# A change to a kernel

A Trainium2 kernel in raw Bass. Each change is traced through the code before it is run; then its result is given, and at the end why.

## The inputs

From the reference program:

~~~python
kernel_name = 'mk_gnn_resnorm_d4_gnn_r32_5a6bf7'
~~~

The reference program's inputs, by name, type and shape:

~~~text
x: float32 [3125, 128]
src: int32 [100000]
dst: int32 [100000]
edge_attr_64: float32 [100000, 64]
edge_type_32: int32 [100000]
edge_type_500: int32 [100000]
L0_gnn_rel_embedding: float32 [500, 128]
L0_gnn_W_e1: float32 [128, 384]
L0_gnn_W_e2: float32 [1, 128]
L1_gnn_Wq: float32 [128, 128]
L1_gnn_bq: float32 [128]
L1_gnn_Wk: float32 [128, 128]
L1_gnn_bk: float32 [128]
L1_gnn_Wv: float32 [128, 128]
L1_gnn_bv: float32 [128]
L1_gnn_We: float32 [64, 128]
L1_gnn_Wskip: float32 [128, 128]
L1_gnn_bskip: float32 [128]
L1_gnn_g1: float32 [128]
L1_gnn_b1: float32 [128]
L1_gnn_g2: float32 [128]
L1_gnn_b2: float32 [128]
L1_gnn_Wf1: float32 [128, 512]
L1_gnn_bf1: float32 [512]
L1_gnn_Wf2: float32 [512, 128]
L1_gnn_bf2: float32 [128]
L2_gnn_W_r: float32 [32, 128, 128]
L2_gnn_Wq_w: float32 [128, 128]
L2_gnn_Wq_b: float32 [128]
L2_gnn_Wk_w: float32 [384, 128]
L2_gnn_Wk_b: float32 [128]
L2_gnn_rule_emb: float32 [100, 128]
L2_gnn_bias: float32 [128]
L2_gnn_ln_gamma: float32 [128]
L2_gnn_ln_beta: float32 [128]
L2_gnn_rule_ids: int32 [4]
L3_gnn_W1_l: float32 [128, 128]
L3_gnn_W1_r: float32 [128, 128]
L3_gnn_att1: float32 [4, 32]
L3_gnn_b1: float32 [128]
L3_gnn_W2_l: float32 [128, 128]
L3_gnn_W2_r: float32 [128, 128]
L3_gnn_att2: float32 [4, 32]
L3_gnn_b2: float32 [128]
~~~

## The kernel

This version passes the check below. Parts that the changes do not touch are left out, as marked.

~~~python
import concourse.bass as bass
from concourse import mybir
from contextlib import ExitStack, contextmanager
F32, BF16 = mybir.dt.float32, mybir.dt.bfloat16
I32, U32, U16, U8 = mybir.dt.int32, mybir.dt.uint32, mybir.dt.uint16, mybir.dt.uint8
ALU = mybir.AluOpType
ACT = mybir.ActivationFunctionType
AX = mybir.AxisListType
ENG = mybir.EngineType
P = 128
N, E, D = 3125, 100000, 128
NT = (N + P - 1) // P
NPAD = NT * P
NLAST = N - (NT - 1) * P
RELS, TYPES = 500, 32
ED = 64
ROWS = 125
ECOL, NCOL = E // ROWS, N // ROWS
ACOL = ECOL + NCOL
ALL = E + N
U = 4
C = 16
HD = 8
G = -(-(ALL // P + NT) // C)
SEQ = G * P
BOTH = 4 * NT
# ... lines 27 to 32 stand in the diff
STEPS = C // U
# ... lines 34 to 38 left out
class Count:
    def __init__(self, sem):
        self.sem, self.n = sem, 0
# ... lines 42 to 44 left out
    def wait(self, eng):
        eng.wait_ge(self.sem, self.n)
    def link(self, eng, ins):
        self.inc(ins)
        self.wait(eng)
class Marks:
    pass
class Step:
# ... lines 53 to 57 left out
    def wait(self, eng):
        eng.wait_ge(self.count.sem, self.i * self.per + (self.count.n + self.k))
    def link(self, eng, ins):
        self.inc(ins)
        self.wait(eng)
    def wait_for(self, eng, k):
        eng.wait_ge(self.count.sem, self.i * self.per + (self.count.n + k))
# ... lines 65 to 72 left out
def gnn_kernel(nc, A, out):
    ctx = ExitStack()
    with ctx:
        nc_dram = lambda name, shape, dt=F32: nc.dram_tensor("scr_" + name, shape, dt, kind="Internal")
# ... lines 77 to 82 stand in the diff
            def rows_moved(self, n):
                return moved[:n]
            def __call__(self, name):
                self.counts.append(Count(self.stack.enter_context(nc.semaphore(name))))
# ... lines 87 to 93 left out
                    def _(sp):
                        for c in self.counts:
                            sp.sem_clear(c.sem)
                self.stack.close()
        d_dst = nc_dram("tab_dst", [NPAD, W0])
        d_kv = nc_dram("tab_kv", [NPAD, 2 * D])
# ... lines 100 to 105 stand in the diff
        ident = sb("ident", [P, P])
# ... lines 107 to 113 left out
        eid_i = sb("eid_i", [P, LIST_COLS], U32)
# ... lines 115 to 119 left out
        sbt = sb("sbt", [1, EG * C + U], I32)
# ... lines 121 to 124 left out
        XT = sb("xt", [P, SEQ])
        FW = sb("fw", [P, SEQ])
# ... lines 127 to 131 left out
        def over(buf, at, shape, dt=F32, parts=P):
# ... lines 133 to 146 left out
        at = Marks()
        def constants():
            sem = Phase()
            s_x, s_p, s_v = sem("c_x"), sem("c_pool"), sem("c_vec")
            with sem.block() as block:
# ... lines 152 to 183 left out
                def _(sp):
                    sp.wait_ge(s_v.sem, 1)
                    s_x.inc(sp.dma_start(X[:, 0:NT - 1, :],
# ... lines 187 to 192 stand in the diff
        SK, SW = over(LAF, 0, [COLS]), over(LAF, COLS, [COLS])
        SBUCKETS = over(LAF, 2 * COLS, [COLS], BF16)
        SJUNK = over(LAF, 2 * COLS + COLS // 2, [COLS], BF16)
        SIGNED = over(LAF, 3 * COLS, [BOTH + 1])
# ... lines 197 to 214 left out
        def records():
            sem = Phase()
            s_l, s_v, s_a, s_pe, s_p = sem("r_l"), sem("r_v"), sem("r_a"), sem("r_pe"), sem("r_p")
            dst, kind, src, rel = (over(FW, i * ECOL, [ECOL], I32, ROWS) for i in range(4))
# ... lines 219 to 226 left out
            with sem.block() as block:
                @block.sync
                def _(sp):
                    for t, name in ((dst, "dst"), (kind, "edge_type_32"), (src, "src"), (rel, "edge_type_500")):
                        s_l.inc(sp.dma_start(t, A[name].rearrange("(p c) -> p c", p=ROWS)), 16)
                @block.gpsimd
                def _(pool):
                    s_p.inc(pool.iota(node, [[1, NCOL]], base=0, channel_multiplier=NCOL))
                    s_p.inc(pool.iota(own, [[64, NCOL]], base=TYPES, channel_multiplier=64 * NCOL))
                    s_p.inc(pool.iota(eid[:, 0:ECOL], [[1, ECOL]], base=0, channel_multiplier=ECOL))
                    s_p.inc(pool.iota(number, [[0, 1]], base=0, channel_multiplier=1, allow_small_or_imprecise_dtypes=True))
                    s_p.inc(pool.iota(ENDS[:, 0:NT], [[64 * P, NT]], base=64 * (P - NIL) - 1, channel_multiplier=0,
                                      allow_small_or_imprecise_dtypes=True))
                    s_p.inc(pool.iota(LEVELS, [[-1, BOTH]], base=0, channel_multiplier=0, allow_small_or_imprecise_dtypes=True))
# ... lines 241 to 285 left out
                def _(act):
                    act.wait_ge(s_v.sem, at.buckets)
                    for d in range(half):
                        if d:
                            act.wait_ge(s_a.sem, d)
                        s_a.inc(act.activation(junk[1], buckets, ACT.Sign, bias=LEVELS[:, d:d + 1],
                                               accum_out=signed[:, d + 1:d + 2]))
                @block.tensor
                def _(pe):
                    pe.wait_ge(s_v.sem, at.counted)
                    add_counts(pe, s_pe, NT)
        def records_by_src():
            sem = Phase()
            s_v, s_pe, s_p = sem("rs_v"), sem("rs_pe"), sem("rs_p")
            with sem.block() as block:
                @block.gpsimd
                def _(pool):
                    s_p.inc(pool.iota(ENDS, [[2 * P, BOTH]], base=2 * P - 1 - NILS, channel_multiplier=0,
                                      allow_small_or_imprecise_dtypes=True))
                @block.vector
                def _(dve):
# ... lines 307 to 311 left out
                    fill_up(dve, s_v, SK, float(NILS), BOTH)
                    s_v.wait(dve)
                    s_v.inc(dve.tensor_scalar(KA, SK, signs[:, 0:1], None, ALU.mult))
                @block.tensor
# ... lines 316 to 322 stand in the diff
            steps = [(k, j) for k in range(1, 18) for j in range(k - 1, -1, -1)]
            last = len(steps) - 1
# ... lines 325 to 342 left out
            with sem.block() as block:
                @block.vector
                def _(dve):
                    for s, (k, j) in enumerate(steps):
# ... lines 347 to 355 left out
                        if s:
                            dve.wait_ge(s_v.sem, at.keys)
# ... lines 358 to 386 left out
                def _(pe):
                    for s in range(len(steps)):
                        if turned(s):
                            for b, t, n in ((bank(s), (KA, KB)[s % 2], key_done[s]), (bank(s) + 2, (WA, WB)[s % 2], word_done[s - 1])):
                                pe.wait_ge(s_v.sem, n)
# ... lines 392 to 398 stand in the diff
            s_v, s_pe, s_p, s_c = sem(tag + "_v"), sem(tag + "_pe"), sem(tag + "_p"), sem(tag + "_c")
            cum, found = over(XT, 6440, [n]), FOUND[:, 0:n]
            tile_no, tiles = over(XT, 6410, [8], F32, Q), over(XT, 6420, [8], F32, Q)
            begun = over(XT, 2048, [8, n], F32, Q)
            flat = over(XT, 5000, [tiles_n], I32, 1)
            rec = over(FW, 0, [tiles_n, 2])
            to = rec.rearrange("p (q b) w -> p w b q", b=8)
            with sem.block() as block:
# ... lines 407 to 412 stand in the diff
                    v.inc(dve.memset(into[:, :], 0))
                    if n == BOTH:
# ... lines 415 to 437 left out
                def _(act):
                    for h in range(2):
                        act.wait_ge(s_pe.sem, h + 3)
                        s_c.inc(act.activation(to[:, 0, h * 4:(h + 1) * 4, :],
                                               PS[:, 6 + h, 0:4 * Q].rearrange("p (b q) -> p b q", b=4), ACT.Copy))
                @block.tensor
                def _(pe):
# ... lines 445 to 449 left out
                    pe.wait_ge(s_v.sem, at.placed)
# ... lines 451 to 458 left out
        def source_list(rec):
# ... lines 460 to 464 left out
            with sem.block() as block:
                @block.vector
                def _(dve):
                    s_v.inc(dve.tensor_copy(keyi, rec[:, :, 0]))
                    s_v.link(dve, dve.tensor_scalar(reli, word, P - 1, None, ALU.bitwise_and))
                    s_v.inc(dve.tensor_scalar(SDST[:, 0:EG * C].bitcast(I32), word, 9, 4095, ALU.logical_shift_right, ALU.bitwise_and))
                    s_v.link(dve, dve.tensor_scalar(keyi, keyi, 2 * P - 1, None, ALU.bitwise_and))
# ... lines 472 to 477 stand in the diff
            kind = over(XT, 0, [G * C], I32)
            pad = over(XT, G * C, [G * C])
            key = rec[:, :, 0]
            word = rec.bitcast(I32)[:, :, 1]
# ... lines 482 to 495 left out
        PLACE = sb("place", [P, 2, 2 * P])
        def turn(tag, src, dst):
# ... lines 498 to 501 left out
            with sem.block() as block:
                @block.vector
                def _(dve):
                    for h in range(2):
                        dve.sem_inc(s_here[h].sem, 1)
                    with dve.Fori(0, G // 4) as i:
                        for h in range(2):
                            dve.wait_ge(s_turned[h].sem, i + 1)
                            dve.tensor_copy(PLACE[:, h, :], src[:, bass.ds((i * 4 + 2 * h) * P, 2 * P)])\
                                .then_inc(s_here[h].sem, 1)
                @block.tensor
                def _(pe):
                    for h in range(2):
                        pe.sem_inc(s_turned[h].sem, 1)
# ... lines 516 to 523 left out
                def _(act):
                    for h in range(2):
                        act.sem_inc(s_copied[h].sem, 1)
                    with act.Fori(0, G // 4) as i:
                        for h in range(2):
# ... lines 529 to 535 stand in the diff
            keyi = over(FW, G * C, [G, C], I32)
            rep = over(TT, 0, [G, C, HD])
            by_group = rec.rearrange("p c g w -> p w g c")
            gc = lambda t: t[:, 0:G * C].rearrange("p (g c) -> p g c", c=C)
            with sem.block() as block:
                @block.vector
                def _(dve):
# ... lines 543 to 558 left out
                    s_v.link(dve, dve.tensor_copy(keyi, by_group[:, 0]))
# ... lines 560 to 565 stand in the diff
            with sem.block() as block:
                @block.tensor
                def _(pe):
                    pe.matmul(PS[:, 2, 0:1], up8[:, :], LAF[:, SEQ - 1:SEQ], start=True, stop=True)
                    pe.matmul(PS[:, 2, 1:2], down8[:, :], LAF[:, 0:1], start=True, stop=True).then_inc(s_pe.sem, 1)
                @block.vector
                def _(dve):
# ... lines 573 to 578 left out
                    s_v.inc(dve.tensor_reduce(whole[:, 1:2], flag[:, 1:SEQ + 1], AX.X, ALU.min))
        WCAT = over(TT, 0, [512])
        BIAS = over(TT, 512, [512], F32, 1)
        XT5 = over(TT, 1024, [5, P])
# ... lines 583 to 589 stand in the diff
            s_here, s_stored = sem(tag + "_here"), sem(tag + "_stored")
            turns, whole = NT // 5, 16 * len(sends)
            qt = QT[:, 0:NT * keep].rearrange("p (t q) -> p t q", q=keep)
            with sem.block() as block:
                @block.tensor
                def _(pe):
                    def turn_tile(j):
                        pe.transpose(PS[:, j % 2, 0:P], FIVE[:, j, :], ident[:, :]).then_inc(s_t.sem, 1)
                    with pe.Fori(0, turns) as i:
                        pe.wait_ge(s_here.sem, i + 1)
                        turn_tile(0)
                        for j in range(5):
# ... lines 602 to 605 left out
                            m = pe.matmul(PS[:, 2 + j, 0:width], XT5[:, j, :], WCAT[:, 0:width], start=True, stop=not bias)
# ... lines 607 to 612 stand in the diff
                    with act.Fori(0, turns) as i:
                        act.wait_ge(s_t.sem, i * 5 + 1)
                        act.activation(FIVE, src[:, bass.ds(i * 5, 5), :], ACT.Copy).then_inc(s_here.sem, 1)
# ... lines 616 to 619 left out
                def _(dve):
                    dve.sem_inc(s_v.sem, 5)
                    dve.sem_inc(s_stored.sem, 5)
                    with dve.Fori(0, turns) as i:
                        for j in range(5):
                            dve.wait_ge(s_pe.sem, i * 5 + j + 1)
                            at = bass.ds(i * 5 + j, 1)
# ... lines 627 to 634 left out
                def _(sp):
                    base = sends[0][0]
                    with sp.Fori(0, turns) as i:
# ... lines 638 to 647 left out
                        for j in range(5):
                            sp.wait_ge(s_st[j].sem, i * whole + whole)
                            sp.sem_inc(s_stored.sem, 1)
        class Norms:
# ... lines 652 to 669 left out
            def roots(self, act):
                for n in self.asked:
                    act.wait_ge(self.s_v.sem, n)
# ... lines 673 to 683 stand in the diff
        ATT = over(FW, 2048, [2, U, P], F32, ED)
        SUM = over(FW, 3072, [2, U, D])
        PROD = over(FW, 4096, [2, U, D])
        VOUT = over(TT, 0, [T, U, D])
# ... lines 688 to 695 left out
        def ask(dve, idx, rows, at):
            return dve.tensor_copy(idx, rows[:, bass.ds(at, U)])
        def gather(pool, idx, table, ring, s_land):
            for j in range(U):
                pool.indirect_dma_start(out=ring[:, j, :], out_offset=None, in_=table,
                                        in_offset=bass.IndirectOffsetOnAxis(ap=idx[:, j:j + 1], axis=0))\
                    .then_inc(s_land.sem, 16)
        def tiles_of(eng, which, table, at, n=C, top=NT - 1):
            _, tiles = nc.values_load_multi_w_load_instructions(
                table[0:1, bass.ds(at, n)], engines=(which,), min_val=0, max_val=top,
                skip_runtime_bounds_check_because="the sort writes tile numbers below NT")
            return tiles
        def scores(tag, kind, table, width, qw):
# ... lines 709 to 722 stand in the diff
            def qps(b):
# ... lines 724 to 726 left out
            with sem.block() as block:
                @block.gpsimd
                def _(pool):
                    with pool.Fori(0, G) as i:
                        for k in range(T):
                            if not mha:
                                pool.wait_ge(s_stored.sem, i * T + k + 1)
# ... lines 734 to 746 stand in the diff
                    for b in range(2):
                        one_hot(dve, OH16[:, b, :, :], dl, b * U).then_inc(s_oh.sem, 1)
                    with dve.Fori(0, G) as i:
                        t = Step(s_v, i, T * ops)
                        for k in range(T):
# ... lines 752 to 754 left out
                            dve.wait_ge(s_land[k].sem, i * landed + (s_land[k].n + landed))
# ... lines 756 to 788 left out
                def _(pe):
# ... lines 790 to 804 left out
                    with pe.Fori(0, G) as i:
                        tiles = tiles_of(pe, ENG.PE, bt, i * C + U)
# ... lines 807 to 814 stand in the diff
                            pe.wait_ge(s_ohc.sem, i * T + k + 2)
# ... lines 816 to 826 left out
                def _(act):
                    def copy_one_hots(b):
                        act.activation(OHT[:, b, :, :], turned(b), ACT.Copy).then_inc(s_ohc.sem, 1)
# ... lines 830 to 845 stand in the diff
                        sp.wait_ge(s_spill[k].sem, i * 16 + 16)
                        sp.sem_inc(s_stored.sem, 1)
                    sp.sem_inc(s_stored.sem, T)
                    with sp.Fori(0, G) as i:
                        for k in range(T):
                            if mha:
                                sp.wait_ge(s_v.sem, i * (T * ops) + k * ops + 1)
                            else:
                                sp.wait_ge(s_land[k].sem, i * landed + (s_land[k].n + landed))
                            rows = VOUT[:, k, :, :] if mha else RING[:, k, :, 0:D]
                            sp.dma_start(d_spill[bass.ds(i, 1), :, k * U:(k + 1) * U, :]
                                         .rearrange("g p c d -> (g p) c d"), rows).then_inc(s_spill[k].sem, 16)
# ... lines 858 to 868 left out
        def softmax(tag, flag, whole, divide, scale=1.0):
# ... lines 870 to 874 left out
            with sem.block() as block:
                @block.vector
                def _(dve):
                    v = s_v
                    def ask(what):
                        stages.append((v.n, what))
                        dve.wait_ge(s_pe.sem, len(stages))
# ... lines 882 to 937 left out
                def _(act):
                    act.wait_ge(s_v.sem, at.shifted)
                    act.activation(XT[:, :], XT[:, :], ACT.Exp, scale=scale).then_inc(s_a.sem, 1)
# ... lines 941 to 944 left out
        def aggregate(tag, labels, heads, add, eps=0.0):
            sem = Phase()
            s_v, s_sum = sem(tag + "_v"), sem(tag + "_sum")
            s_land = [sem(f"{tag}_land{k}") for k in range(T)]
            s_end = sem(tag + "_end")
            W = D + heads
            landed = 16
# ... lines 952 to 965 left out
            with sem.block() as block:
                @block.vector
                def _(dve):
                    def build(t, i, k):
                        dve.wait_ge(s_land[k].sem, i * landed + (s_land[k].n + landed))
# ... lines 971 to 979 left out
                    def turn_of(i, last):
# ... lines 981 to 999 left out
                    for k in range(2):
                        build(s_v, 0, k)
                        s_v.wait(dve)
                        dve.sem_inc(s_v.sem, U)
# ... lines 1004 to 1012 left out
                    rows = total[:, :, 0:D]
# ... lines 1014 to 1034 left out
                def _(pool):
                    for k in range(T):
                        distance(pool, hot(k), labels, k * U).then_inc(s_dist.sem, 1)
                    with pool.Fori(1, G) as i:
                        for k in range(T):
                            pool.wait_ge(s_sum.sem, i * T + (k + 1 - T))
                            distance(pool, hot(k), labels, i * C + k * U).then_inc(s_dist.sem, 1)
                @block.scalar
                def _(act):
                    act.sem_inc(s_sq.sem, 1)
# ... lines 1045 to 1056 left out
                def _(sp):
                    def load(i, k):
                        sp.dma_start(VIN[:, k, :, :], d_spill[bass.ds(i, 1), :, k * U:(k + 1) * U, :]
                                     .rearrange("g p c d -> (g p) c d")).then_inc(s_land[k].sem, 16)
# ... lines 1061 to 1066 left out
            for k in range(T):
                s_land[k].n += landed * G
# ... lines 1069 to 1075 stand in the diff
            REL = over(FW, 512, [4, D], F32, ROWS)
# ... lines 1077 to 1080 left out
            with sem.block() as block:
                @block.sync
                def _(sp):
# ... lines 1084 to 1089 stand in the diff
                    for a in range(3):
# ... lines 1091 to 1100 left out
                def _(dve):
# ... lines 1102 to 1111 left out
                    s_v.inc(dve.tensor_copy(WREL[:, D:D + 1], PS[:, 1, 1:2]))
# ... lines 1113 to 1120 stand in the diff
            s_v, s_pe, s_a = sem("l0r_v"), sem("l0r_pe"), sem("l0r_a")
            whole = NT * P
            with sem.block() as block:
                @block.vector
                def _(dve):
                    s_v.inc(dve.tensor_tensor(each, bc(ident[:, :], 1, NT), bc(QT0[:, :, D], 2, P), ALU.mult))
                @block.tensor
                def _(pe):
                    pe.wait_ge(s_v.sem, 1)
# ... lines 1130 to 1135 stand in the diff
                        a, z = b * 512, min(whole, b * 512 + 512)
                        act.wait_ge(s_pe.sem, b + 1)
                        s_a.inc(act.activation(flat(ALPHAS)[:, a:z], PS[:, b, 0:z - a], ACT.Copy))
        def layer0_edges(tag):
# ... lines 1140 to 1149 left out
            s_gate = sem(tag + "_gate")
            s_land = sem.rows_moved(T)
            landed = 16 * U
# ... lines 1153 to 1155 left out
            turned = lambda k: PS[:, 4 + k % 2, 0:256].bitcast(BF16)
# ... lines 1157 to 1167 stand in the diff
                        for j in range(U):
                            ins = dve.tensor_scalar(ONE[:, k, j, :], iota16[:, :], rdl[:, bass.ds(at + j, 1)], None, ALU.is_equal)
# ... lines 1170 to 1174 left out
                    for k in range(T - 1):
                        ask(dve, I1[:, k, :], SDST, k * U).then_inc(s_done.sem, 1)
# ... lines 1177 to 1181 left out
                    dve.sem_inc(s_v.sem, per)
                    s_v.n += per
                    with dve.Fori(0, EG) as i:
                        tiles = tiles_of(dve, ENG.DVE, sbt, i * C, C + U)
                        t = Step(s_v, i, T * per)
                        for k in range(T):
# ... lines 1188 to 1194 left out
                            dve.wait_ge(s_land[k].sem, i * landed + (s_land[k].n + landed))
# ... lines 1196 to 1201 left out
                            ask(dve, I1[:, (k - 1) % T, :], SDST, i * C + (k + 3) * U).then_inc(s_done.sem, 1)
# ... lines 1203 to 1208 left out
                    dve.wait_ge(s_sum.sem, EG * T + 1)
# ... lines 1210 to 1245 left out
                def _(act):
# ... lines 1247 to 1252 left out
                    with act.Fori(0, EG) as i:
                        for k in range(T):
                            act.wait_ge(s_v.sem, i * (T * per) + (base + k * per + 4))
                            act.activation(SC[:, k, 2, :], SC[:, k, 1, :], ACT.Exp, scale=-1.0).then_inc(s_w.sem, 1)
                            act.wait_ge(s_t.sem, i * T + k + 3)
# ... lines 1258 to 1264 stand in the diff
            S, Z = over(TT, 4200, [NT]), over(TT, 4232, [NT])
            own = over(FW, 0, [NT, D])
            with sem.block() as block:
                @block.vector
                def _(dve):
# ... lines 1270 to 1276 left out
                    v.link(dve, dve.tensor_tensor(own, own, ACC[:, :, 0:D], ALU.add))
# ... lines 1278 to 1287 stand in the diff
            with sem.block() as block:
                @block.sync
                def _(sp):
                    for n, w in enumerate(names):
                        s_l.inc(sp.dma_start(WCAT[:, n * D:(n + 1) * D], A["L1_gnn_W" + w][:, :]), 16)
                        s_l.inc(sp.dma_start(BIAS[:, n * D:(n + 1) * D], row_of("L1_gnn_b" + w)), 16)
                    s_l.wait(sp)
                @block.vector
                def _(dve):
# ... lines 1297 to 1303 stand in the diff
            with sem.block() as block:
                @block.sync
                def _(sp):
                    s_l.inc(sp.dma_start(WE, A["L1_gnn_We"][:, :]), 16)
                    s_l.wait(sp)
# ... lines 1309 to 1314 left out
                def _(dve):
                    s_v.link(dve, dve.tensor_scalar(off, dlm[:, 0:G * C].rearrange("p (g c) -> p g c", c=C),
                                                    NEG, -BIG, ALU.is_ge, ALU.mult))
                    s_v.inc(dve.tensor_tensor(LA[:, :, :, :], LA[:, :, :, :], bc(off, 3, HD), ALU.add))
# ... lines 1319 to 1343 left out
                def _(dve):
                    dve.wait_ge(s_l.sem, 128)
                    norms.norm(dve, H, over(FW, 0, [NT, D]), RWS[:, 0, :], RWS[:, 1, :])
                @block.scalar
                def _(act):
                    norms.roots(act)
# ... lines 1350 to 1354 left out
            with sem.block() as block:
                @block.gpsimd
                def _(pool):
                    pool.sem_inc(s_t.sem, 1)
                    with pool.Fori(0, NT // 5) as i:
                        pool.wait_ge(s_t.sem, i * 5 + 1)
                        pool.tensor_copy(hin, H[:, bass.ds(i * 5, 5), :]).then_inc(s_here.sem, 1)
                @block.tensor
                def _(pe):
# ... lines 1364 to 1370 left out
                    pe.sem_inc(s_add.sem, 1)
# ... lines 1372 to 1383 left out
                def _(act):
                    with act.Fori(0, NT // 5) as i:
                        for j in range(5):
                            act.wait_ge(s_up.sem, i * 5 + j + 1)
                            for c in range(4):
                                act.activation(gT[:, j, c, :], PS[:, 1 + j, c * P:(c + 1) * P], ACT.Gelu, bias=BF1[:, c:c + 1])\
                                   .then_inc(s_g.sem, 1)
                @block.vector
                def _(dve):
# ... lines 1393 to 1395 left out
                    with dve.Fori(0, NT // 5) as i:
                        turned(i, 0)
                        for j in range(5):
# ... lines 1399 to 1401 left out
                            at = bass.ds(i * 5 + j, 1)
                            dve.tensor_tensor(HID[:, at, :], H[:, at, :], PS[:, 6:7, 0:D], ALU.add).then_inc(s_add.sem, 1)
# ... lines 1404 to 1408 left out
                def _(dve):
                    norms.norm(dve, HID, over(FW, 0, [NT, D]), RWS[:, 2, :], RWS[:, 3, :])
                    s_v.link(dve, dve.tensor_tensor(X[:, :, :], X[:, :, :], HID, ALU.add))
                    norms.norm(dve, X[:, :, :], over(FW, 0, [NT, D]))
                @block.scalar
                def _(act):
                    norms.roots(act)
        def layer2():
# ... lines 1417 to 1424 left out
            RID = over(FW, 660, [1], U32, 4)
# ... lines 1426 to 1430 left out
            with sem.block() as block:
# ... lines 1432 to 1442 left out
                def _(pool):
                    pool.wait_ge(s_id.sem, 16)
                    pool.indirect_dma_start(out=RULE, out_offset=None, in_=A["L2_gnn_rule_emb"][:, :],
                                            in_offset=bass.IndirectOffsetOnAxis(ap=RID, axis=0)).then_inc(s_r.sem, 16)
                    s_r.n += 16
                    s_r.wait(pool)
# ... lines 1449 to 1484 left out
            with sem.block() as block:
                @block.gpsimd
                def _(pool):
                    with pool.Fori(0, NT) as i:
                        pool.wait_ge(s_t.sem, i + 1)
                        pool.tensor_copy(xin, X[:, bass.ds(i, 1), :]).then_inc(s_here.sem, 1)
                @block.tensor
                def _(pe):
                    pe.sem_inc(s_t.sem, 1)
# ... lines 1494 to 1501 left out
                def copies(eng, copy, h):
                    eng.sem_inc(s_c[h].sem, 2)
                    with eng.Fori(0, NT) as i:
                        if h == 1:
                            eng.wait_ge(s_t.sem, i + 2)
                            copy(xT, PS[:, 4, 0:P]).then_inc(s_tc.sem, 1)
                        for n in range(h, 8, 2):
                            m = n // 4
                            eng.wait_ge(s_stored.sem, i * 2 + m + 1)
                            eng.wait_ge(s_pe.sem, i * 8 + n + 1)
                            copy(stages[m][:, n % 4, :], PS[:, n % 2 + 2 * (n // 2 % 2), :]).then_inc(s_c[h].sem, 1)
                @block.vector
                def _(dve):
                    copies(dve, dve.tensor_copy, 0)
                @block.scalar
                def _(act):
                    copies(act, lambda o, i: act.activation(o, i, ACT.Copy), 1)
                @block.sync
                def _(sp):
                    sp.sem_inc(s_stored.sem, 2)
                    with sp.Fori(0, NT) as i:
# ... lines 1523 to 1527 left out
                        for m in range(2):
                            sp.wait_ge(s_st[m].sem, i * 16 + 16)
                            sp.sem_inc(s_stored.sem, 1)
# ... lines 1531 to 1540 left out
                def _(dve):
                    al = ALPHA.rearrange("p (g c) -> p g c", c=C)
                    s_v.link(dve, dve.tensor_reduce(al, LA[:, :, :, 0:4], AX.X, ALU.add))
                    s_v.inc(dve.tensor_scalar(al, al, 0.25, None, ALU.mult))
# ... lines 1545 to 1551 left out
                def _(sp):
                    for n, w in enumerate(("bias", "ln_gamma", "ln_beta")):
                        s_l.inc(sp.dma_start(ROW2[:, n, :], rows_of("L2_gnn_" + w)), 16)
                @block.vector
                def _(dve):
                    dve.wait_ge(s_l.sem, 48)
                    s_v.link(dve, dve.tensor_tensor(H, H, bc(ROW2[:, 0, :], 1, NT), ALU.add))
                    norms.norm(dve, H, over(FW, 0, [NT, D]), ROW2[:, 1, :], ROW2[:, 2, :])
                    s_v.link(dve, dve.tensor_scalar(H, H, 0.0, None, ALU.max))
                    s_v.link(dve, dve.tensor_tensor(X[:, :, :], X[:, :, :], H, ALU.add))
                    norms.norm(dve, X[:, :, :], over(FW, 0, [NT, D]))
                @block.scalar
                def _(act):
                    norms.roots(act)
        def gatv2(n, src, final):
# ... lines 1567 to 1571 left out
                def _(sp):
                    s_l.inc(sp.dma_start(WCAT[:, 0:D], A[f"L3_gnn_W{n}_r"][:, :]), 16)
                    s_l.inc(sp.dma_start(WCAT[:, D:2 * D], A[f"L3_gnn_W{n}_l"][:, :]), 16)
                    s_l.inc(sp.dma_start(ATTW, A[f"L3_gnn_att{n}"].rearrange("h c -> (h c)").rearrange("(a m) -> a m", a=1)
                                         .to_broadcast([P, D])), 16)
                    s_l.wait(sp)
# ... lines 1578 to 1588 left out
            with sem.block() as block:
                @block.sync
                def _(sp):
                    s_l.inc(sp.dma_start(ROW1, rows_of(f"L3_gnn_b{n}")), 16)
                    s_l.wait(sp)
                    if final:
                        sp.wait_ge(s_v.sem, at.final)
# ... lines 1596 to 1611 left out
                def _(act):
                    norms.roots(act)
        constants()
        records()
# ... lines 1616 to 1629 stand in the diff
        turn("dt", TT, LAF)
# ... lines 1631 to 1650 left out
~~~

## The check

Each version is built for the chip and then run in the instruction-level simulator with its race detector on. The run must end, and the outputs must be finite and agree with the reference within bounds. A version can fail by a data race, a semaphore race, a deadlock, NaN or inf, wrong values, a read of memory that it has not written, or a refusal by the build. The simulator fills memory that was never written with NaN and refuses most reads of bytes that still belong to an earlier tile.

## Change 1, to the kernel above

~~~diff
--- before.py
+++ after.py
@@ -27,6 +27,7 @@
 EG = -(-((E + (P - 1) * BOTH) // P) // C)
 LIST_COLS = max(EG, G) * C + C
 NIL = 4095
+SLOTS = 20
 NILS = 32767
 BIG = 1.0e30
 NEG = 256.0
@@ -77,6 +78,10 @@
         def sb(name, shape, dt=F32):
             return ctx.enter_context(nc.sbuf_tensor("sb_" + name, shape, dt))
         moved = [Count(ctx.enter_context(nc.semaphore(f"rows_moved{k}"))) for k in range(5)]
+        attr_gate = Count(ctx.enter_context(nc.semaphore("attr_gate")))
+        attr_here = [Count(ctx.enter_context(nc.semaphore(f"attr_here{n}"))) for n in range(SLOTS + 1)]
+        attr_kept = [Count(ctx.enter_context(nc.semaphore(f"attr_kept{n}"))) for n in range(SLOTS + 1)]
+        attr_index = Count(ctx.enter_context(nc.semaphore("attr_index")))
         class Phase:
             def __init__(self):
                 self.stack, self.counts = ExitStack(), []
@@ -100,6 +105,7 @@
         d_xl = nc_dram("tab_xl", [NPAD, D])
         d_msg = nc_dram("tab_msg", [NPAD * TYPES, 2 * D])
         d_spill = nc_dram("spill", [G, P, C, D])
+        d_attr = nc_dram("attr", [G, P, C, ED])
         X = sb("x", [P, NT, D])
         ACC = sb("acc", [P, NT, W0])
         QT = sb("qt", [P, NT * LQ])
@@ -187,6 +193,7 @@
                                          A["x"][0:(NT - 1) * P, :].rearrange("(t p) d -> p t d", p=P)), 16)
                     s_x.inc(sp.dma_start(X[0:NLAST, NT - 1, :], A["x"][(NT - 1) * P:N, :]), 16)
                     s_x.wait(sp)
+        T = STEPS
         LAF = LA[:, :, :, :].rearrange("p g c h -> p (g c h)")
         KA, KB = over(TT, 0, [COLS]), over(TT, COLS, [COLS])
         WA, WB = over(TT, 2 * COLS, [COLS]), over(TT, 3 * COLS, [COLS])
@@ -316,7 +323,7 @@
                 def _(pe):
                     pe.wait_ge(s_v.sem, 2)
                     add_counts(pe, s_pe, BOTH)
-        def sort(tag, counts):
+        def sort(tag, counts, attrs=(0, 0)):
             sem = Phase()
             s_v, s_a, s_pe, s_count = sem(tag + "_v"), sem(tag + "_a"), sem(tag + "_pe"), sem(tag + "_count")
             mask = [over(TT, 4 * COLS + h * (COLS // 4), [COLS // 2], U16) for h in range(2)]
@@ -392,7 +399,13 @@
                                 for c in range(8):
                                     m = pe.transpose(psum(b)[:, c * P:(c + 1) * P], t[:, c * P:(c + 1) * P], ident[:, :])
                                 s_pe.inc(m)
-        def place(tag, n, tiles_n, into):
+                @block.gpsimd
+                def _(pool):
+                    fetch_attrs(pool, attrs)
+                @block.sync
+                def _(sp):
+                    store_attrs(sp, attrs)
+        def place(tag, n, tiles_n, into, attrs=(0, 0)):
             Q = tiles_n // 8
             assert Q * 8 == tiles_n
             sem = Phase()
@@ -407,6 +420,7 @@
                 @block.gpsimd
                 def _(pool):
                     s_p.inc(pool.iota(tile_no, [[1, 8]], base=0, channel_multiplier=8, allow_small_or_imprecise_dtypes=True))
+                    fetch_attrs(pool, attrs)
                 @block.vector
                 def _(dve):
                     v = s_v
@@ -472,6 +486,29 @@
                     s_v.inc(dve.tensor_copy(rdl[:, 0:EG * C], reli))
                     s_v.inc(dve.tensor_copy(sdl[:, 0:EG * C], keyi))
         LIST = over(KEPT, 0, [C, G, 4], I32)
+        ATTRS = over(LAF, 0, [SLOTS + 1, U, ED])
+        ATTR_ROWS = over(LAF, (SLOTS + 1) * U * ED, [U], I32)
+        def attr_rows(pool, rows, slot):
+            for j in range(U):
+                pool.indirect_dma_start(out=ATTRS[:, slot, j, :], out_offset=None, in_=A["edge_attr_64"][:, :],
+                                        in_offset=bass.IndirectOffsetOnAxis(ap=rows(j).bitcast(U32), axis=0))\
+                    .then_inc(attr_here[slot].sem, 16)
+        def fetch_attrs(pool, span):
+            for s in range(*span):
+                g, k, slot = s // (T - 1), s % (T - 1), s % SLOTS
+                if s >= SLOTS:
+                    pool.wait_ge(attr_kept[slot].sem, 16 * (s // SLOTS))
+                pool.sem_inc(attr_gate.sem, 1)
+                attr_rows(pool, lambda j: LIST[:, k * U + j, g, 2:3], slot)
+        def store_attrs(sp, span):
+            for s in range(*span):
+                g, k, slot = s // (T - 1), s % (T - 1), s % SLOTS
+                sp.wait_ge(attr_here[slot].sem, 16 * U * (s // SLOTS + 1))
+                sp.dma_start(d_attr[g, :, k * U:(k + 1) * U, :], ATTRS[:, slot, :, :]).then_inc(attr_kept[slot].sem, 16)
+        def attr_kept_all(eng):
+            for n in range(SLOTS):
+                eng.wait_ge(attr_kept[n].sem, 16 * len(range(n, (T - 1) * G, SLOTS)))
+            eng.wait_ge(attr_kept[SLOTS].sem, 16 * G + 16)
         def target_list(rec):
             sem = Phase()
             s_v = sem("tl_v")
@@ -529,7 +566,7 @@
                             act.wait_ge(s_turned[h].sem, i + 2)
                             act.activation(dst[:, bass.ds((i * 4 + 2 * h) * P, 2 * P)], PS[:, h, 0:2 * P], ACT.Copy)\
                                .then_inc(s_copied[h].sem, 1)
-        def keys(tag, rec, shift, first):
+        def keys(tag, rec, shift, first, attrs=(0, 0), stores=(0, 0)):
             sem = Phase()
             s_v = sem(tag + "_v")
             keyf, tmp = over(FW, 0, [G, C]), over(FW, 2 * G * C, [G, C])
@@ -560,6 +597,12 @@
                     if shift:
                         s_v.link(dve, dve.tensor_scalar(keyi, keyi, shift, None, ALU.logical_shift_right))
                     s_v.inc(dve.tensor_copy(rep, bc(keyi, 3, HD)))
+                @block.gpsimd
+                def _(pool):
+                    fetch_attrs(pool, attrs)
+                @block.sync
+                def _(sp):
+                    store_attrs(sp, stores)
         def flags(tag, flag, whole):
             sem = Phase()
             s_v, s_pe = sem(tag + "_v"), sem(tag + "_pe")
@@ -583,7 +626,7 @@
         FIVE = over(TT, 1664, [5, P])
         STAGE = over(FW, 0, [5, 512])
         HID = over(LAF, 0, [NT, D])
-        def project(tag, src, width, keep, adds, sends, bias=True):
+        def project(tag, src, width, keep, adds, sends, bias=True, attrs=(0, 0)):
             sem = Phase()
             s_t, s_pe, s_a, s_v = sem(tag + "_t"), sem(tag + "_pe"), sem(tag + "_a"), sem(tag + "_v")
             s_st = [sem(f"{tag}_st{j}") for j in range(5)]
@@ -607,6 +650,9 @@
                             if bias:
                                 m = pe.matmul(PS[:, 2 + j, 0:width], ones[0:1, :], BIAS[:, 0:width], start=False, stop=True)
                             m.then_inc(s_pe.sem, 1)
+                @block.gpsimd
+                def _(pool):
+                    fetch_attrs(pool, attrs)
                 @block.scalar
                 def _(act):
                     act.sem_inc(s_t.sem, 1)
@@ -673,11 +719,9 @@
                     act.activation(self.var, self.var, ACT.Sqrt).then_inc(self.s_a.sem, 1)
         row_of = lambda name: A[name].rearrange("(a n) -> a n", a=1)
         rows_of = lambda name: row_of(name).to_broadcast([P, D])
-        T = STEPS
         RING = over(XT, 0, [T, U, 2 * D])
         RING2 = over(XT, T * U * 2 * D, [T, U, ED])
         IDX = over(XT, T * U * (2 * D + ED), [T, U], U32)
-        IDX2 = over(XT, T * U * (2 * D + ED + 1), [T, U], U32)
         OH = over(FW, 0, [2, U, P])
         OH16 = over(FW, 0, [2, U, P], BF16)
         OHT = over(FW, 1024, [2, U, P])
@@ -709,14 +753,14 @@
             mha, rules, gat = kind == "mha", kind == "rules", kind == "gatv2"
             sem = Phase()
             s_done = sem(tag + "_done")
-            s_gate, s_gate2 = sem(tag + "_gate"), sem(tag + "_gate2")
+            s_gate = sem(tag + "_gate")
             s_land = sem.rows_moved(T)
             s_spill, s_stored = [sem(f"{tag}_spill{k}") for k in range(T)], sem(tag + "_stored")
             s_oh, s_ohT, s_ohc, s_q = (sem(tag + x) for x in ("_oh", "_ohT", "_ohc", "_q"))
             s_v, s_at, s_atc, s_e = sem(tag + "_v"), sem(tag + "_at"), sem(tag + "_atc"), sem(tag + "_e")
             qt = QT[:, 0:NT * qw].rearrange("p (t q) -> p t q", q=qw)
-            gathers = 2 if mha else 1
-            landed = 16 * U * gathers
+            landed = 16 * U
+            s_attr = [sem(f"{tag}_attr{k}") for k in range(T)]
             ops = {"mha": 3, "rules": 6, "gatv2": 3}[kind]
             def turned(b):
                 return PS[:, b, 0:U * P // 2].bitcast(BF16).rearrange("p (a d) -> p a d", d=P)
@@ -734,13 +778,9 @@
                             pool.wait_ge(s_done.sem, i * T + k + 1)
                             pool.sem_inc(s_gate.sem, 1)
                             gather(pool, IDX[:, k, :], table[:, :], RING[:, k, :, 0:width], s_land[k])
-                            if mha:
-                                gather(pool, IDX2[:, k, :], A["edge_attr_64"][:, :], RING2[:, k, :, :], s_land[k])
                 @block.vector
                 def _(dve):
                     def ask_step(k, at):
-                        if mha:
-                            ask(dve, IDX2[:, k, :], eid_i, at)
                         ask(dve, IDX[:, k, :], prj_i if rules else src_i, at).then_inc(s_done.sem, 1)
                     for k in range(T):
                         ask_step(k, k * U)
@@ -807,8 +847,7 @@
                         for k in range(T):
                             b = k % 2
                             if mha:
-                                pe.wait_ge(s_land[k].sem, i * landed + (s_land[k].n + landed))
-                                pe.sem_inc(s_gate2.sem, 1)
+                                pe.wait_ge(s_attr[k].sem, i * 16 + 16)
                                 for j in range(U):
                                     m = pe.transpose(PS[0:ED, 6 + b, j * P:(j + 1) * P], RING2[:, k, j, :], ident[:, :])
                                 m.then_inc(s_at.sem, 1)
@@ -830,16 +869,28 @@
                     for b in range(2):
                         act.wait_ge(s_ohT.sem, b + 1)
                         copy_one_hots(b)
-                    with act.Fori(0, G) as i:
+                    def attrs(i, k):
+                        act.dma_start(RING2[:, k, :, :], d_attr[bass.ds(i, 1), :, k * U:(k + 1) * U, :]
+                                      .rearrange("g p c d -> (g p) c d")).then_inc(s_attr[k].sem, 16)
+                    def turn_of(i, last):
                         for k in range(T):
                             b = k % 2
                             if mha:
                                 act.wait_ge(s_at.sem, i * T + k + 1)
+                                if not last:
+                                    attrs(i + 1, k)
                                 act.activation(ATT[:, b, :, :].rearrange("p a d -> p (a d)"), PS[0:ED, 6 + b, :], ACT.Copy)\
                                    .then_inc(s_atc.sem, 1)
                             act.wait_ge(s_ohT.sem, i * T + k + 3)
                             act.wait_ge(s_q.sem, i * T + k + 1)
                             copy_one_hots(b)
+                    if mha:
+                        attr_kept_all(act)
+                        for k in range(T):
+                            attrs(0, k)
+                    with act.Fori(0, G - 1) as i:
+                        turn_of(i, False)
+                    turn_of(G - 1, True)
                 @block.sync
                 def _(sp):
                     def stored(i, k):
@@ -1069,7 +1120,7 @@
         QT0 = QT[:, 0:NT * (D + 1)].rearrange("p (t q) -> p t q", q=D + 1)
         RELS = over(FW, 5200, [4, W0], F32, ROWS)
         ALPHAS = over(TT, 2400, [NT, P])
-        def layer0_tables():
+        def layer0_tables(attrs, more):
             W1 = over(FW, 0, [3, D])
             W1T = over(XT, 0, [3, D])
             w2 = over(FW, 400, [1])
@@ -1084,6 +1135,9 @@
                     s_l.inc(sp.dma_start(W1, A["L0_gnn_W_e1"].rearrange("d (a f) -> d a f", a=3)), 16)
                     s_l.inc(sp.dma_start(w2, A["L0_gnn_W_e2"].rearrange("a d -> d a")), 16)
                     s_l.inc(sp.dma_start(REL, A["L0_gnn_rel_embedding"].rearrange("(t p) d -> p t d", p=ROWS)), 16)
+                @block.gpsimd
+                def _(pool):
+                    fetch_attrs(pool, attrs)
                 @block.tensor
                 def _(pe):
                     pe.wait_ge(s_l.sem, 48)
@@ -1113,8 +1167,8 @@
                     s_v.inc(dve.tensor_copy(RELT, PS[:, 2, :].rearrange("p (r n) -> p r n", r=4)[:, :, 0:ROWS]))
                     dve.wait_ge(s_pe.sem, 2)
                     s_v.inc(dve.tensor_copy(RELS[:, :, 0:D + 1], PS[0:ROWS, 3:7, 0:D + 1]))
-            project("l0p", X, 2 * D + 3, D + 1, None, [(D + 1, 2 * D + 3, d_dst)])
-        def source_rows():
+            project("l0p", X, 2 * D + 3, D + 1, None, [(D + 1, 2 * D + 3, d_dst)], attrs=more)
+        def source_rows(attrs, stores):
             each = over(XT, 0, [NT, P])
             flat = lambda t: t.rearrange("p t n -> p (t n)")
             sem = Phase()
@@ -1130,6 +1184,12 @@
                     for b in range(-(-whole // 512)):
                         a, z = b * 512, min(whole, b * 512 + 512)
                         s_pe.inc(pe.matmul(PS[:, b, 0:z - a], ones[:, :], flat(each)[:, a:z], start=True, stop=True))
+                @block.gpsimd
+                def _(pool):
+                    fetch_attrs(pool, attrs)
+                @block.sync
+                def _(sp):
+                    store_attrs(sp, stores)
                 @block.scalar
                 def _(act):
                     for b in range(-(-whole // 512)):
@@ -1157,11 +1217,28 @@
             with sem.block() as block:
                 @block.gpsimd
                 def _(pool):
-                    with pool.Fori(0, EG) as i:
+                    def rows(i):
                         for k in range(T):
                             pool.wait_ge(s_done.sem, i * T + k + 1)
                             pool.sem_inc(s_gate.sem, 1)
                             gather(pool, I1[:, k, :], d_dst[:, :], RA[:, k, :, :], s_land[k])
+                    pool.sem_inc(attr_kept[SLOTS].sem, 16)
+                    with pool.Fori(0, G) as i:
+                        rows(i)
+                        pool.wait_ge(attr_kept[SLOTS].sem, i * 16 + 16)
+                        pool.tensor_copy(ATTR_ROWS, LIST[:, C - U:C, bass.ds(i, 1), 2].rearrange("p c g -> p (c g)"))\
+                            .then_inc(attr_index.sem, 1)
+                        pool.wait_ge(attr_index.sem, i + 1)
+                        pool.sem_inc(attr_gate.sem, 1)
+                        attr_rows(pool, lambda j: ATTR_ROWS[:, j:j + 1], SLOTS)
+                    with pool.Fori(G, EG) as i:
+                        rows(i)
+                @block.sync
+                def _(sp):
+                    with sp.Fori(0, G) as i:
+                        sp.wait_ge(attr_here[SLOTS].sem, i * (16 * U) + 16 * U)
+                        sp.dma_start(d_attr[bass.ds(i, 1), :, C - U:C, :].rearrange("g p c d -> (g p) c d"),
+                                     ATTRS[:, SLOTS, :, :]).then_inc(attr_kept[SLOTS].sem, 16)
                 @block.vector
                 def _(dve):
                     def rel_one_hots(k, at):
@@ -1258,7 +1335,7 @@
                             copy_one_hots((k + 2) % T)
             for k in range(T):
                 s_land[k].n += landed * EG
-        def layer0_nodes():
+        def layer0_nodes(attrs):
             sem = Phase()
             s_v, s_a = sem("l0f_v"), sem("l0f_a")
             norms = Norms(s_v, s_a)
@@ -1278,10 +1355,16 @@
                     v.link(dve, dve.tensor_tensor(own, own, bc(Z, 2, D), ALU.mult))
                     v.link(dve, dve.tensor_tensor(X[:, :, :], X[:, :, :], own, ALU.add))
                     norms.norm(dve, X[:, :, :], own)
+                @block.gpsimd
+                def _(pool):
+                    fetch_attrs(pool, attrs)
+                @block.sync
+                def _(sp):
+                    store_attrs(sp, attrs)
                 @block.scalar
                 def _(act):
                     norms.roots(act)
-        def layer1_tables():
+        def layer1_tables(attrs):
             sem = Phase()
             s_l, s_v = sem("l1w_l"), sem("l1w_v")
             names = ("q", "k", "v", "skip")
@@ -1297,7 +1380,7 @@
                     dve.wait_ge(s_l.sem, 128)
                     s_v.inc(dve.tensor_scalar(WCAT[:, 0:D], WCAT[:, 0:D], 0.25, None, ALU.mult))
                     s_v.inc(dve.tensor_scalar(BIAS[:, 0:D], BIAS[:, 0:D], 0.25, None, ALU.mult))
-            project("l1p", X, 4 * D, D, (3 * D, 4 * D), [(D, 3 * D, d_kv)])
+            project("l1p", X, 4 * D, D, (3 * D, 4 * D), [(D, 3 * D, d_kv)], attrs=attrs)
         def layer1():
             sem = Phase()
             s_l = sem("l1e_l")
@@ -1616,14 +1699,14 @@
         sort("ds", True)
         target_list(place("dp", NT, G * C, bt))
         records_by_src()
-        sort("ss", False)
-        source_list(place("sp", BOTH, EG * C, sbt))
-        layer0_tables()
-        source_rows()
+        sort("ss", False, (0, 108))
+        source_list(place("sp", BOTH, EG * C, sbt, (108, 110)))
+        layer0_tables((110, 112), (112, 124))
+        source_rows((124, 126), (108, 126))
         layer0_edges("l0")
-        layer0_nodes()
-        layer1_tables()
-        keys("kk", LIST, 0, True)
+        layer0_nodes((126, 133))
+        layer1_tables((133, 152))
+        keys("kk", LIST, 0, True, (152, 156), (133, 156))
         turn("kt", TT, LAF)
         flags("kf", cK, whole_k)
         keys("dk", LIST, 6, False)
~~~

### Trace

1. Hunks, in order.
 - Constants: `SLOTS = 20`.
 - Persistent semaphores: `attr_gate`, `attr_here[21]`, `attr_kept[21]`, `attr_index`. DRAM: `d_attr [G, P, C, ED]`.
 - `T = STEPS` moves up.
 - `sort`, `place`, `keys`, `project`, `layer0_tables`, `source_rows`, `layer0_nodes`: a gpsimd body `fetch_attrs`, and in some a sync body `store_attrs`.
 - New views `ATTRS`, `ATTR_ROWS` on `LAF`, with the helpers.
 - `scores`: `IDX2`, `s_gate2` and the second gather go. `s_attr[k]` and ACT-issued loads into `RING2` come. The ACT loop becomes `turn_of`, with its last trip peeled.
 - `layer0_edges`: the pool loop is split at G, with slot 20 and a sync store loop.
 - Calls: spans 0-108, 108-110, 110-112, 112-124, 124-126, 126-133, 133-152, 152-156; stores 0-108, 108-126, 126-133, 133-156.

2. Constants. NT = 25 and ALL = 103125, so ALL // P = 805 and 805 + 25 = 830. G = 52 and SEQ = 6656. T = 16 / 4 = 4, so (T - 1) * G = 156, the end of the last span. EG: (100000 + 127 * 100) // 128 = 880, over 16 gives 55, so `Fori(G, EG)` covers 52..54 and the pool loop still makes 55 trips. The fetch spans join without gap, and so do the store spans.

3. Space in `LAF`. `LAF` is `p (g c h)`: 52 * 16 * 8 = 6656 words. `ATTRS` takes 21 * 4 * 64 = 5376 words and `ATTR_ROWS` the next 4. Both fit. Slot n occupies words 256n..256n+255.

4. Do fetches and stores wait on each other for ever? Fetch s waits `attr_kept[slot] >= 16 * (s // SLOTS)`, the completion of store s - 20.
 - In `sort`, s = 20 needs store 0, issued by SP in the same block once `attr_here[0]` is 64. s = 107 needs store 87, same block.
 - s = 108..125 need 88..105, issued in sort.
 - 126..132 need 106..112; sort issues up to 107 and `source_rows` up to 125.
 - 133..151 need 113..131, issued by `layer0_nodes` up to 132.
 - 152..155 need 132..135; 133..135 are issued by SP in the same `keys` block, and their rows were fetched in `project`.
 Every wait has an earlier or concurrent producer, so no cycle.

5. Can partial counts satisfy a wait? Each slot has its own pair. Four gathers give 4 * 16 = 64, and SP waits `16 * U * (s // SLOTS + 1)`, so 64, 128, and so on. The next fetch of that slot waits for the full store count. The Trainium skill (DMA page) warns about two DMAs in flight sharing one semaphore; here the four gathers are waited for only as a full set and no fifth is issued before the store has finished. Closed by `pool.wait_ge(attr_kept[slot].sem, ...)`.

6. Slot 20 in `layer0_edges`. Pool adds 16 first. Trip 0 waits 16, copies indices, waits `attr_index >= 1`, and gathers 64. SP waits 64 and stores, making `attr_kept[20]` 32. Trip 1 waits 32; trip 51 waits 832. The final value is 16 + 52 * 16 = 848, matching `16 * G + 16`. `ATTR_ROWS` is overwritten only after the store, hence after the gathers read it. The `attr_index` wait also covers the Pool-to-Pool ordering. Closed.

7. `d_attr` coverage. Slots 0..19 write k = 0..2, that is c = 0..11, for g = 0..51; slot 20 writes c = 12..15. The source `[P, 4, 64]` matches the destination. `attr_kept_all` waits 16 * 8 for n = 0..15 and 16 * 7 for n = 16..19: 16 * 8 + 4 * 7 = 156. ACT reads `d_attr` only after that. The index words come from `LIST`; the lines of `target_list` that fill it are left out, so padded records' ids cannot be checked.

8. `RING2` in `scores`. ACT loads trip 0 for all four k, and PE waits `s_attr[k] >= i * 16 + 16`, then transposes and raises `s_at`. ACT waits `s_at >= i * T + k + 1` before `attrs(i + 1, k)` overwrites that slot. At i = 50 it loads group 51, and the peeled trip loads nothing. PE's last wait is 51 * 16 + 16 = 832, from 52 loads. `landed` is now 64 for `s_land`, matching one set of four gathers. Both `s_gate2` and its only printed increment go together. Closed by the `s_at` wait.

9. Start of the life of `ATTRS`. The first fetch in `sort("ss")` writes words 0..255, formerly `SK`. `records_by_src` reads `SK` for `KA` on the vector engine in an earlier block, which the next block follows. Whether `SW` is still read during the sort stands in left-out lines, so nothing is concluded there.

10. End of the life of `ATTRS`: who next writes `LAF`? The printed calls are `keys("kk", LIST, 0, True, (152, 156), (133, 156))` and then `turn("kt", TT, LAF)`. In `turn`, ACT executes `act.activation(dst[:, bass.ds((i * 4 + 2 * h) * P, 2 * P)], ...)` with dst = `LAF`. Trip 0, h = 0 writes words 0..255, which is slot 0. Trip 0, h = 1 writes slot 1. Trip 7, h = 1 writes words 3840..4095, slot 15.

11. Which stores still read these slots? The last users are s = 140 for slot 0, 141 for slot 1, 155 for slot 15, and 136..139 for slots 16..19. SP does `sp.dma_start(d_attr..., ATTRS[:, slot, :, :]).then_inc(attr_kept[slot].sem, 16)` and its body ends. Fetches 152..155 wait for stores 132..135 only. The next printed waits on `attr_kept` are in `attr_kept_all(act)` inside `scores`, which the mha phase reaches after `turn` and `flags`. Untouched lines cannot name a semaphore that this change creates.

12. Does something else order them? The block's end gathers the engines' instruction streams, and SP's stream is past `dma_start` while the transfer is not. The Trainium skill (DMA page) says ordering comes from the completion semaphore at its full increment. Could `turn`'s own waits help? They are on `s_turned`, `s_here` and `s_copied`, none fed by the stores. Could the later stores cover the earlier ones? No completion of 136..155 is waited for, and the same page states that DMAs of one queue do not complete in order. The kernel's neighbouring blocks end with `s_l.wait(sp)` or a wait on `s_st[j]`, so they rely on explicit waits. The suspicion therefore stands: ACT's write of slot 0 is unordered with the DMA read of store 140, and likewise up to slot 19.

13. Other block ends. After `place` and `project` only gathers into `LAF` remain in flight, each covered by a later `attr_here` wait. After `sort`, stores up to 107 may remain, but refetches wait on `attr_kept`. Only the handover to `turn("kt", ...)` lacks a wait.

14. Weighing. Counts, spans, space and the `RING2` exchange hold. The first fault met is the write-after-read between the last `store_attrs` DMAs and `turn`'s writes into `LAF`, present on every schedule as a missing edge, even if real timing often lets the stores finish. The forecast is a data race. The remaining doubt is whether left-out block handling waits for outstanding transfers.

Verdict before the run: it fails with a data race (chance of passing: 17 in 100).

### Result

The version failed with a data race.

~~~text
RaceCondition: Single-core race (core 0)
WRITE(sb_la) without proper synchronization with prior op READ(sb_la) that updates attr_kept0 to 128, but this WRITE only waited on attr_kept0 >= 112. The prior op is SDMA packets on HWDGE queue of SP (qSPDynamicHW) engines 0,1,2,3,4,5,6,7,8,9,10,11,12,13,14,15 (#259 on engine 0).
Prior Instruction I-9281 :  SP DMACopy wait:S[attr_here0]>=512 out=[dt.float32@scr_attr_set+6029824:[[1024, 128], [1, 256]]] in=[dt.float32@sb_la_set:[[6656, 128], [1, 256]]] queue=qSPDynamicHW mode=Copy oob_is_err=True cce_op=AluOpType.bypass single_packet=False ant_dge_precooked=True  update:S[attr_kept0]+=16
Current Instruction I-9419 : ACT Activation out=[dt.float32@sb_la_set:R[Activation_tmp_9417][[6656, 128], [1, 256]]] in=[dt.float32@psum_set:[[4096, 128], [1, 256]], 0, 1, 0] func=ActivationFunctionType.Copy  update:S[kt_copied0]++1
~~~

## Trying a fix

Step 12 found it: 128 is `attr_kept0` after store 140; 112 is what fetch 140 awaited. The write is `turn("kt", TT, LAF)`. Slot 20's last store has the same gap: 848 against the pool's 832. The `kk` block must await every slot before `LAF` passes on.

~~~diff
--- before.py
+++ after.py
@@ -604,4 +604,6 @@
                 def _(sp):
                     store_attrs(sp, stores)
+                    if stores[1]:
+                        attr_kept_all(sp)
         def flags(tag, flag, whole):
             sem = Phase()
~~~

SP now holds the `kk` block open until slots 0..15 reach 128, slots 16..19 reach 112 and slot 20 reaches 848. All those stores are issued by then, so the wait can end, and `turn` writes `LAF` after the last read. Other `keys` calls have `stores` (0, 0) and skip it. The remaining risk is a later fault hidden by this one, in the rewritten `scores` loop or in left-out lines. Chance of passing: 83 in 100.

The patched version passed the check.

The passing run bears out the cause, and the wait cures it for slots 0 to 19; the patched version was not run on a chip. The sentence above that slot 20's last store has the same gap is false: within one ring a later packet's write comes after an earlier packet's read, store 126 follows that store on SP's queue over the same 16 engines, and fetch 146 waits for store 126 before the `kk` block. For `LAF` the wait on slot 20 is therefore not needed. The patch keeps the whole change. It gives up any overlap of the last stores with the block's end and `turn`, and leaves `attr_kept_all(act)` in `scores` already satisfied. The same wait on ACT at the start of `turn("kt", ...)` would be another place.

## Why change 1 failed

By the Trainium skill's DMA page, a transfer has landed once its full completion count has arrived; nothing before `turn` waited for that count of stores 136..155. Before the change nothing printed stored edge attributes out of `LAF`: they were gathered straight into `RING2` under `s_land`, which PE awaited.

A chip is exposed too: an overwrite during the read would put turned keys into `d_attr`. How often the timing allows that is not run.

The trace in hindsight. The forecast was right. Steps 10 to 12 decided it.



Step 13, "After `place` and `project` only gathers into `LAF` remain in flight", is false. After `place`, fetches 108 and 109 have waited for stores 88 and 89, so stores 90..107 may be in flight; later refetches wait for them.

Step 12's account of the block's end rested on left-out lines; the failing run settles that the block's end does not wait for SP's stores. Steps 7 and 9 left the fill of `LIST` and the use of `SW` open; the pass finds no fault there in the simulator.

To carry over. When a change spreads asynchronous stores issued by SP out of a borrowed buffer over several phases, check that each slot's last read, any special slot's included, is ordered before a compute instruction of the buffer's next owner writes: by its own final completion count, or by the awaited full count of a later DMA on all the same rings. A slot-reuse wait covers the previous store, not the last one.
